# A change to a kernel

A Trainium2 kernel in raw Bass. Each change is traced through the code before it is run; then its result is given, and at the end why.

## The inputs

From the reference program:

~~~python
kernel_name = 'mk_dlrm_tower_d1_rec_r8_f5af3c'
~~~

The reference program's inputs, by name, type and shape:

~~~text
dense_ctx: float32 [2048, 16]
ids: int32 [2048, 27]
tbl_0: float32 [1000, 128]
tbl_1: float32 [1250, 128]
tbl_2: float32 [1000, 128]
tbl_3: float32 [1000, 128]
tbl_4: float32 [1250, 128]
tbl_5: float32 [1250, 128]
tbl_6: float32 [125000, 128]
tbl_7: float32 [12500, 128]
tbl_8: float32 [1250, 128]
tbl_9: float32 [12500, 128]
tbl_10: float32 [1250, 128]
tbl_11: float32 [1250, 128]
tbl_12: float32 [1250, 128]
tbl_13: float32 [1250, 128]
tbl_14: float32 [1250, 128]
tbl_15: float32 [12500, 128]
tbl_16: float32 [1000, 128]
tbl_17: float32 [12500, 128]
tbl_18: float32 [1000, 128]
tbl_19: float32 [12500, 128]
tbl_20: float32 [1000, 128]
tbl_21: float32 [1250, 128]
tbl_22: float32 [12500, 128]
tbl_23: float32 [1000, 128]
tbl_24: float32 [1000, 128]
tbl_25: float32 [1000, 128]
tbl_26: float32 [1000, 128]
W_top1: float32 [367, 512]
b_top1: float32 [512]
W_top2: float32 [512, 256]
b_top2: float32 [256]
W_top3: float32 [256, 1]
~~~

## The kernel

This version passes the check below.

~~~python
from contextlib import ExitStack
import numpy as np
import concourse.bass as bass
from concourse import mybir
F32 = mybir.dt.float32
F32R = mybir.dt.float32r
I32 = mybir.dt.int32
ALU = mybir.AluOpType
ACT = mybir.ActivationFunctionType
P = 128
B, NF, D, CTX = 2048, 27, 128, 16
H1, H2 = 512, 256
TILES = 2
PAIRS = B // (TILES * P)
W = TILES * P
SIZES = [1000, 1250, 1000, 1000, 1250, 1250, 125000, 12500, 1250, 12500, 1250, 1250, 1250, 1250,
         1250, 12500, 1000, 12500, 1000, 12500, 1000, 1250, 12500, 1000, 1000, 1000, 1000]
MM_ROWS, CH = 1000, 8
MP = MM_ROWS // CH
NM = 8
MM_TABLES = [f for f in range(NF) if SIZES[f] == MM_ROWS][:NM]
GATHERED = [f for f in range(NF) if f not in MM_TABLES]
NG = len(GATHERED)
SLOTS = GATHERED + MM_TABLES
PARTS = 2
STAGES = 4
OH = 4
LOOK_TABLES, TR_TABLES = 2, 4
TR = [range(a, min(a + TR_TABLES, NG)) for a in range(0, NG, TR_TABLES)]
NT = len(TR)
LATE = range(NM - TR_TABLES, NM)
class Jobs:
    def __init__(self, look, look_by_dve, tr):
        self.look, self.tr, self.all = look, tr, look + TILES * tr
        self.bank = [k % 2 for k in range(look)] + TILES * [0, 2, 3, 4, 5, 1][:tr]
        self.by_dve = look_by_dve + TILES * [k % 2 for k in range(tr)]
    def after_tile(self, t):
        return range(self.look + (t + 1) * self.tr)
ACT_ONEHOTS = (5, 7)
EVERY = Jobs(NM // LOOK_TABLES, [0, 1, 0, 0], NT)
FINAL = Jobs((NM - len(LATE)) // LOOK_TABLES, [0, 1], NT + 1)
DVE_JOBS = sum(EVERY.by_dve)
ACT_JOBS = EVERY.all - DVE_JOBS
NJ = NF - 1
Q, G = 4, 32
GS = 8
STEPS = G // GS
SHIFTS, RUN = NF // 2, 9
PAIRS_CH = SHIFTS * RUN
KCH = NF // RUN
CTX_CH = [P - PAIRS_CH, CTX - (P - PAIRS_CH), 0]
K1 = [PAIRS_CH + n for n in CTX_CH]
JEXT = NF + SHIFTS
SLOT = 32
GM = (Q - 1) * SLOT + NF
MLP_JOBS = 6
BANKS = 2
N1, N2 = H1 // P, H2 // P
LAST_LAYERS = [("z", 0), ("h1", 0), ("z", 1), ("h2", 0), ("h1", 1), ("y", 0), ("h2", 1), ("y", 1)]
def first_layer_rows():
    rows = []
    for c in range(KCH):
        for s in range(1, SHIFTS + 1):
            for r in range(RUN):
                i = c * RUN + r
                a, b = sorted((SLOTS[i], SLOTS[(i + s) % NF]))
                rows.append(b * (b - 1) // 2 + a)
        rows += [NF * (NF - 1) // 2 + sum(CTX_CH[:c]) + k for k in range(CTX_CH[c])]
    return rows
def dlrm_tower(nc, ids, ids_mm, ident_in, dense_ctx, tables, W1, b1, W2, b2, W3, out):
    with ExitStack() as ctx:
        def sb(name, shape, dt):
            return ctx.enter_context(nc.sbuf_tensor(name, shape, dt))
        def ps(name, shape):
            return ctx.enter_context(nc.psum_tensor(name, shape, F32))
        def sem(name):
            return ctx.enter_context(nc.semaphore(name))
        def sb_view(tile, first, dims, start=0, count=P):
            full = tile[:]
            pitch = full.ap[0][0]
            return bass.AP(full.tensor, start * pitch + first, [[pitch, count], *dims])
        ident = sb("ident", [P, P], F32)
        row_of = sb("row_of", [P, CH], F32)
        row_of_i = sb("row_of_i", [P, CH], I32)
        w1_sb = sb("w1_sb", [P, KCH, H1], F32)
        w2_sb = sb("w2_sb", [P, N1, H2], F32)
        w3_sb = sb("w3_sb", [P, N2], F32)
        b1_sb = sb("b1_sb", [P, N1], F32)
        b2_sb = sb("b2_sb", [P, N2], F32)
        parts = sb("parts", [P, NM, PARTS, CH * D], F32R)
        idx = sb("idx", [P, TILES, NF], I32)
        rows = sb("rows", [P, TILES, NG, D], F32)
        late_rows = sb("late_rows", [P, TILES, len(LATE), D], F32)
        ids_b = sb("ids_b", [P, NM, W], I32)
        ids_f = sb("ids_f", [P, NM, W], F32)
        onehot = sb("onehot", [P, OH, CH, W], F32R)
        embT = sb("embT", [P, TILES, P, SLOT], F32)
        blocks = sb("blocks", [P, TILES, NJ, G], F32)
        turned = sb("turned", [P, TILES, JEXT * 32], F32)
        z = sb("z", [P, TILES, KCH, P], F32)
        zT = sb("zT", [P, KCH, W], F32)
        h1 = sb("h1", [P, N1, W], F32)
        h2 = sb("h2", [P, N2, W], F32)
        y = sb("y", [1, W], F32)
        stage = [turned[:, t, 0:CH * D] for t in range(TILES)] + [
            sb_view(h1, 0, [[1, CH * D]]), sb_view(blocks, 0, [[1, CH * D]])]
        emb_ps = [ps(f"emb_ps{k}", [P, 512]) for k in range(2)]
        gram_ps = [ps(f"gram_ps{k}", [P, 2, 512]) for k in range(2)]
        mlp_ps = [ps(f"mlp_ps{k}", [P, 512]) for k in range(2)]
        s_const = sem("s_const")
        s_w1 = sem("s_w1")
        s_stage = [sem(f"s_stage{k}") for k in range(STAGES)]
        s_high = sem("s_high")
        s_low = sem("s_low")
        s_rowi = sem("s_rowi")
        s_row = sem("s_row")
        s_pad = sem("s_pad")
        s_idx = [sem(f"s_idx{t}") for t in range(TILES)]
        s_idsb = sem("s_idsb")
        s_ids_a = sem("s_ids_a")
        s_conv_a = sem("s_conv_a")
        s_ctx = sem("s_ctx")
        s_rows = [[sem(f"s_rows{t}_{k}") for k in range(NT)] for t in range(TILES)]
        s_late = [sem(f"s_late{t}") for t in range(TILES)]
        pool_waited = sem("pool_waited")
        sp_waited = sem("sp_waited")
        s_ids = sem("s_ids")
        s_onehot = sem("s_onehot")
        s_away = sem("s_away")
        onehot_act = sem("onehot_act")
        emb_filled = sem("emb_filled")
        emb_act = sem("emb_act")
        emb_dve = sem("emb_dve")
        gram_filled = sem("gram_filled")
        gram_dve = sem("gram_dve")
        gram_act = sem("gram_act")
        s_turned = sem("s_turned")
        s_ext = sem("s_ext")
        s_z = sem("s_z")
        mlp_filled = sem("mlp_filled")
        mlp_moved = sem("mlp_moved")
        s_out = sem("s_out")
        def past(eng, s, value):
            if not (isinstance(value, int) and value <= 0):
                eng.wait_ge(s, value)
        def sweep(eng, body):
            body(0, True, False)
            with eng.Fori(1, PAIRS - 1) as p:
                body(p, False, False)
            body(PAIRS - 1, False, True)
        def emb_bank(jobs, job):
            bank = jobs.bank[job]
            return emb_ps[bank][:] if bank < 2 else gram_ps[bank // 2 - 1][:, bank % 2, :]
        def wait_moved(eng, p, jobs, job):
            by_dve = sum(jobs.by_dve[:job + 1])
            if jobs.by_dve[job]:
                eng.wait_ge(emb_dve, p * DVE_JOBS + by_dve)
            else:
                eng.wait_ge(emb_act, p * ACT_JOBS + job + 1 - by_dve)
        def lookup_views(k):
            return (sb_view(embT, NG + LOOK_TABLES * k, [[1, LOOK_TABLES], [SLOT, W]]),
                    emb_ps[k % 2][:].rearrange("d (f b) -> d f b", f=LOOK_TABLES))
        def row_views(jobs, t, k):
            n, slot = (len(TR[k]), TR[k][0]) if k < NT else (len(LATE), NG + LATE[0])
            return (sb_view(embT, t * P * SLOT + slot, [[1, n], [SLOT, P]]),
                    emb_bank(jobs, jobs.look + t * jobs.tr + k)[:, 0:n * P].rearrange("d (f b) -> d f b", f=n))
        def block_views(t, s, q):
            src = gram_ps[s % 2][q * 32:q * 32 + NF, :, 0:4 * Q * NJ].rearrange("i h (g c) -> i h g c", g=4)
            return (sb_view(blocks, t * NJ * G + GS * s, [[4, 2], [1, 4], [G, NJ]], q * 32, NF),
                    src[:, :, :, q * NJ:(q + 1) * NJ])
        block = ctx.enter_context(nc.Block())
        @block.sync
        def _(sp):
            def load_ids(p):
                src = ids_mm[:, bass.ts(p, W)]
                sp.dma_start(ids_b[:], src.partition_broadcast(P)).then_inc(s_idsb, 16)
            def load_first_ids(a, b, landed):
                sp.dma_start(ids_b[:, a:b, :], ids_mm[a:b, 0:W].partition_broadcast(P)).then_inc(landed, 16)
            def load_idx(p, t):
                sp.dma_start(idx[:, t, :], ids[bass.ts(p * TILES + t, P), :]).then_inc(s_idx[t], 16)
            def load_table(k):
                src = tables[MM_TABLES[k]].rearrange("(p c) d -> p (c d)", c=CH)
                sp.dma_start(stage[k % STAGES][0:MP, :], src).then_inc(s_stage[k % STAGES], 16)
            def store_y(p):
                sp.dma_start(out[bass.ts(p, W), :].rearrange("n o -> o n"), y[:]).then_inc(s_out, 16)
            sp.sem_inc(s_out, 16)
            load_idx(0, 0)
            load_idx(0, 1)
            load_first_ids(0, 2, s_ids_a)
            load_table(0)
            load_table(1)
            load_first_ids(2, NM, s_idsb)
            load_table(2)
            load_table(3)
            for k in range(STAGES, NM):
                sp.wait_ge(s_high, k - STAGES + 1)
                sp.wait_ge(s_low, k - STAGES + 1)
                load_table(k)
            sp.dma_start(ident[:], ident_in).then_inc(s_const, 16)
            for c in range(KCH):
                at = sum(K1[:c])
                sp.dma_start(w1_sb[0:K1[c], c, :], W1[at:at + K1[c], :]).then_inc(s_w1, 16)
            sp.dma_start(w2_sb[:], W2.rearrange("(k p) n -> p k n", p=P)).then_inc(s_const, 16)
            with nc.allow_non_contiguous_dma(reason="short vectors, once"):
                sp.dma_start(w3_sb[:], W3.rearrange("(k p) n -> p (k n)", p=P)).then_inc(s_const, 16)
                sp.dma_start(b1_sb[:], b1.rearrange("(k p) -> p k", p=P)).then_inc(s_const, 16)
                sp.dma_start(b2_sb[:], b2.rearrange("(k p) -> p k", p=P)).then_inc(s_const, 16)
            def body(p, first, last):
                if not last:
                    sp.wait_ge(s_ids, p + 1)
                    load_ids(p + 1)
                if first:
                    sp.wait_ge(s_pad, 1)
                past(sp, mlp_filled, (p - 1) * MLP_JOBS + TILES)
                src = dense_ctx[bass.ts(p, W), :].rearrange("(t p) c -> p t c", p=P)
                for c in range(KCH):
                    if CTX_CH[c]:
                        at = sum(CTX_CH[:c])
                        sp.dma_start(z[:, :, c, PAIRS_CH:PAIRS_CH + CTX_CH[c]], src[:, :, at:at + CTX_CH[c]]
                                     ).then_inc(s_ctx, 16)
                if not last:
                    for t in range(TILES):
                        for k in range(NT):
                            sp.wait_ge(s_rows[t][k], (p + 1) * 16 * len(TR[k]))
                            sp.sem_inc(sp_waited, 1)
                        load_idx(p + 1, t)
                if not first:
                    sp.wait_ge(mlp_moved, BANKS + p * MLP_JOBS)
                    store_y(p - 1)
            sweep(sp, body)
            sp.wait_ge(mlp_moved, BANKS + (PAIRS - 1) * MLP_JOBS + len(LAST_LAYERS))
            store_y(PAIRS - 1)
            sp.wait_ge(s_out, (PAIRS + 1) * 16)
        @block.gpsimd
        def _(pool):
            pool.iota(row_of_i[:], [[1, CH]], base=0, channel_multiplier=CH).then_inc(s_rowi, 1)
            def body(p, first, last):
                for t in range(TILES):
                    pool.wait_ge(s_idx[t], (p + 1) * 16)
                    for k in range(NT):
                        past(pool, emb_filled, (p - 1) * EVERY.all + EVERY.look + t * NT + k + 1)
                        pool.sem_inc(pool_waited, 1)
                        for n in TR[k]:
                            f = GATHERED[n]
                            pool.indirect_dma_start(rows[:, t, n, :], None, tables[f],
                                                    bass.IndirectOffsetOnAxis(idx[:, t, f:f + 1], 0)
                                                    ).then_inc(s_rows[t][k], 16)
                    if last:
                        for n, f in enumerate(LATE):
                            g = MM_TABLES[f]
                            pool.indirect_dma_start(late_rows[:, t, n, :], None, tables[g],
                                                    bass.IndirectOffsetOnAxis(idx[:, t, g:g + 1], 0)
                                                    ).then_inc(s_late[t], 16)
            sweep(pool, body)
        @block.scalar
        def _(act):
            def split_high(k):
                act.wait_ge(s_stage[k % STAGES], 16 * (k // STAGES + 1))
                nc.scalar.activation(parts[0:MP, k, 0, :], stage[k % STAGES][0:MP, :], ACT.Copy).then_inc(s_high, 1)
            def make_onehot(f):
                act.wait_ge(s_row, 1)
                act.wait_ge(s_ids, 1)
                act.wait_ge(emb_filled, (f - OH) // LOOK_TABLES + 1)
                for c in range(CH):
                    nc.scalar.activation(onehot[:, f % OH, c, :], ids_f[:, f, :], ACT.Abs,
                                         bias=row_of[:, c:c + 1], scale=-1.0).then_inc(s_away, 1)
                act.wait_ge(s_away, CH * (ACT_ONEHOTS.index(f) + 1))
                nc.scalar.activation(onehot[:, f % OH], onehot[:, f % OH].bitcast(F32), ACT.Relu,
                                     bias=1.0, scale=-1.0).then_inc(onehot_act, 1)
            def move_lookup(p, k):
                act.wait_ge(emb_filled, p * EVERY.all + k + 1)
                nc.scalar.activation(*lookup_views(k), ACT.Copy).then_inc(emb_act, 1)
            def move_rows(p, jobs, t, k):
                act.wait_ge(emb_filled, p * EVERY.all + jobs.look + t * jobs.tr + k + 1)
                nc.scalar.activation(*row_views(jobs, t, k), ACT.Copy).then_inc(emb_act, 1)
            def move_z(p, t):
                act.wait_ge(mlp_filled, p * MLP_JOBS + t + 1)
                nc.scalar.activation(zT[:, :, t * P:(t + 1) * P],
                                     mlp_ps[t][:, 0:KCH * P].rearrange("k (c b) -> k c b", c=KCH),
                                     ACT.Copy).then_inc(mlp_moved, 1)
            def bias_relu(dst, bias, p, job, ns):
                act.wait_ge(mlp_filled, p * MLP_JOBS + job + 1)
                for m, n in enumerate(ns):
                    last = nc.scalar.activation(dst[:, n, :], mlp_ps[job % 2][:, m * W:(m + 1) * W], ACT.Relu,
                                                bias=bias[:, n:n + 1])
                last.then_inc(mlp_moved, 1)
            def move_y(p):
                act.wait_ge(mlp_filled, (p + 1) * MLP_JOBS)
                act.wait_ge(s_out, (p + 1) * 16)
                nc.scalar.activation(y[:], mlp_ps[1][0:1, 0:W], ACT.Copy).then_inc(mlp_moved, 1)
            def keep_blocks(p, t, s):
                step = t * STEPS + s
                act.wait_ge(gram_filled, p * TILES * STEPS + step + 1)
                past(act, s_turned, (p - 1) * TILES + t + 1)
                for q in range(Q):
                    last = nc.scalar.activation(*block_views(t, s, q), ACT.Copy)
                last.then_inc(gram_act, 1)
            def last_layers(kind, t):
                job = LAST_LAYERS.index((kind, t))
                act.wait_ge(mlp_filled, (PAIRS - 1) * MLP_JOBS + job + 1)
                src, cols = mlp_ps[job % 2], bass.ts(t, P)
                if kind == "z":
                    done = nc.scalar.activation(zT[:, :, cols], src[:, 0:KCH * P].rearrange("k (c b) -> k c b", c=KCH),
                                                ACT.Copy)
                elif kind == "y":
                    if t == 0:
                        act.wait_ge(s_out, PAIRS * 16)
                    done = nc.scalar.activation(y[:, cols], src[0:1, 0:P], ACT.Copy)
                else:
                    dst, bias, count = (h1, b1_sb, N1) if kind == "h1" else (h2, b2_sb, N2)
                    for n in range(count):
                        done = nc.scalar.activation(dst[:, n, cols], src[:, bass.ts(n, P)], ACT.Relu,
                                                    bias=bias[:, n:n + 1])
                done.then_inc(mlp_moved, 1)
            def layers(p, step):
                if step == 0:
                    move_z(p, 1)
                elif step == 1:
                    act.wait_ge(s_const, 16 * 5)
                    bias_relu(h1, b1_sb, p, 2, (0, 1))
                    bias_relu(h1, b1_sb, p, 3, (2, 3))
                elif step == 2:
                    bias_relu(h2, b2_sb, p, 4, (0, 1))
                else:
                    move_y(p)
            act.sem_inc(mlp_moved, BANKS)
            for k in range(NM):
                if k == ACT_ONEHOTS[0]:
                    make_onehot(k)
                    move_lookup(0, 0)
                split_high(k)
            make_onehot(ACT_ONEHOTS[1])
            def body(p, first, last):
                jobs = FINAL if last else EVERY
                for k in range(EVERY.look):
                    if k < jobs.look and not jobs.by_dve[k] and not (first and k == 0):
                        move_lookup(p, k)
                    if not first and k < 2:
                        layers(p - 1, k)
                for t in range(TILES):
                    for k in range(jobs.tr):
                        if not jobs.by_dve[jobs.look + t * jobs.tr + k]:
                            move_rows(p, jobs, t, k)
                    if not first:
                        layers(p - 1, 2 + t)
                    for s in range(1, STEPS, 2):
                        if last and t and s == STEPS - 1:
                            last_layers("z", 0)
                        keep_blocks(p, t, s)
                if not last:
                    move_z(p, 0)
            sweep(act, body)
            for kind, t in LAST_LAYERS[1:]:
                last_layers(kind, t)
        @block.vector
        def _(dve):
            def split_low(k):
                dve.wait_ge(s_stage[k % STAGES], 16 * (k // STAGES + 1))
                dve.wait_ge(s_high, k + 1)
                nc.vector.tensor_tensor(parts[0:MP, k, 1, :], stage[k % STAGES][0:MP, :],
                                        parts[0:MP, k, 0, :].bitcast(F32), ALU.subtract).then_inc(s_low, 1)
            def convert_ids(p):
                dve.wait_ge(s_idsb, (p + 1) * 16)
                past(dve, s_onehot, p * NM - len(ACT_ONEHOTS))
                if isinstance(p, int) and p == 1:
                    dve.wait_ge(onehot_act, len(ACT_ONEHOTS))
                nc.vector.tensor_copy(ids_f[:], ids_b[:]).then_inc(s_ids, 1)
                dve.wait_ge(s_ids, p + 1)
            def make_onehot(p, k):
                if k >= OH:
                    dve.wait_ge(emb_filled, p * EVERY.all + (k - OH) // LOOK_TABLES + 1)
                else:
                    past(dve, emb_filled, (p - 1) * EVERY.all + (k + NM - OH) // LOOK_TABLES + 1)
                for c in range(CH):
                    last = nc.vector.tensor_scalar(onehot[:, k % OH, c, :], ids_f[:, k, :], row_of[:, c:c + 1], None,
                                                   ALU.is_equal)
                last.then_inc(s_onehot, 1)
            def move_lookup(p, k):
                dve.wait_ge(emb_filled, p * EVERY.all + k + 1)
                nc.vector.tensor_copy(*lookup_views(k)).then_inc(emb_dve, 1)
            def move_rows(p, jobs, t, k):
                dve.wait_ge(emb_filled, p * EVERY.all + jobs.look + t * jobs.tr + k + 1)
                nc.vector.tensor_copy(*row_views(jobs, t, k)).then_inc(emb_dve, 1)
            def keep_blocks(p, t, s):
                step = t * STEPS + s
                dve.wait_ge(gram_filled, p * TILES * STEPS + step + 1)
                for q in range(Q):
                    last = nc.vector.tensor_copy(*block_views(t, s, q))
                last.then_inc(gram_dve, 1)
            def turn(p, t):
                dve.wait_ge(gram_dve, (p * TILES + t + 1) * (STEPS // 2))
                dve.wait_ge(gram_act, (p * TILES + t + 1) * (STEPS // 2))
                past(dve, s_z, (p - 1) * TILES + t + 1)
                nc.vector.transpose(turned[:, t, 0:NJ * G], blocks[:, t, :, :].rearrange("p j g -> p (j g)")
                                    ).then_inc(s_turned, 1)
                dve.wait_ge(s_turned, p * TILES + t + 1)
                nc.vector.tensor_copy(turned[:, t, NF * 32:], turned[:, t, 0:SHIFTS * 32]).then_inc(s_ext, 1)
                base = t * JEXT * 32
                nc.vector.tensor_copy(sb_view(turned, base + NJ * 32 + NJ - SHIFTS, [[1, SHIFTS]]),
                                      sb_view(turned, base + (NJ - SHIFTS) * 32 + NJ, [[32, SHIFTS]])
                                      ).then_inc(s_ext, 1)
                dve.wait_ge(s_ext, (p * TILES + t + 1) * 2)
                past(dve, mlp_filled, (p - 1) * MLP_JOBS + t + 1)
                src = sb_view(turned, t * JEXT * 32 + 32, [[33 * RUN, KCH], [32, SHIFTS], [33, RUN]])
                dst = z[:, t, :, 0:PAIRS_CH].rearrange("b c (s r) -> b c s r", r=RUN)
                nc.vector.tensor_copy(dst, src).then_inc(s_z, 1)
            dve.memset(z[:, :, 1:, PAIRS_CH:], 0.0).then_inc(s_pad, 1)
            dve.wait_ge(s_rowi, 1)
            nc.vector.tensor_copy(row_of[:], row_of_i[:]).then_inc(s_row, 1)
            dve.memset(embT[:, :, :, NF:], 0.0).then_inc(s_pad, 1)
            dve.wait_ge(s_ids_a, 16)
            nc.vector.tensor_copy(ids_f[:, 0:2, :], ids_b[:, 0:2, :]).then_inc(s_conv_a, 1)
            dve.wait_ge(s_row, 1)
            dve.wait_ge(s_conv_a, 1)
            make_onehot(0, 0)
            split_low(0)
            make_onehot(0, 1)
            split_low(1)
            dve.wait_ge(s_idsb, 16)
            nc.vector.tensor_copy(ids_f[:, 2:, :], ids_b[:, 2:, :]).then_inc(s_ids, 1)
            dve.wait_ge(s_ids, 1)
            for k in range(2, NM):
                if k >= OH:
                    split_low(k)
                if k not in ACT_ONEHOTS:
                    make_onehot(0, k)
                if k < OH:
                    split_low(k)
                if k == LOOK_TABLES * 2:
                    move_lookup(0, 1)
            dve.wait_ge(s_low, NM)
            dve.memset(blocks[:], 0.0).then_inc(s_pad, 1)
            def body(p, first, last):
                jobs = FINAL if last else EVERY
                for k in range(EVERY.look):
                    if k < jobs.look and jobs.by_dve[k] and not first:
                        move_lookup(p, k)
                    if last:
                        continue
                    if not first and (k + 1) * LOOK_TABLES <= NM - OH:
                        for f in range(k * LOOK_TABLES, (k + 1) * LOOK_TABLES):
                            make_onehot(p, OH + f)
                    if k == 1:
                        convert_ids(p + 1)
                    if k == 2 and not first:
                        make_onehot(p + 1, 0)
                        make_onehot(p + 1, 1)
                for t in range(TILES):
                    for k in range(jobs.tr):
                        if jobs.by_dve[jobs.look + t * jobs.tr + k]:
                            move_rows(p, jobs, t, k)
                    if t:
                        turn(p, 0)
                    for s in range(0, STEPS, 2):
                        keep_blocks(p, t, s)
                        if first:
                            make_onehot(p + 1, (t * STEPS + s) // 2)
                        elif not last and s == 0:
                            make_onehot(p + 1, 2 + t)
                turn(p, 1)
            sweep(dve, body)
        @block.tensor
        def _(pe):
            def bank_free(p, jobs, job):
                bank = jobs.bank[job]
                if bank >= 2:
                    t = (job - jobs.look) // jobs.tr
                    past(pe, (gram_dve, gram_act)[bank // 2 - 1], (p * TILES + t) * (STEPS // 2))
                    return
                before = [j for j in range(job) if jobs.bank[j] == bank]
                if before:
                    wait_moved(pe, p, jobs, before[-1])
                elif not (isinstance(p, int) and p == 0):
                    wait_moved(pe, p - 1, EVERY, max(j for j in range(EVERY.all) if EVERY.bank[j] == bank))
            def lookup(p, k):
                bank_free(p, EVERY, k)
                for m in range(LOOK_TABLES):
                    f = k * LOOK_TABLES + m
                    if isinstance(p, int) and p == 0:
                        pe.wait_ge(s_high, f + 1)
                        if f in ACT_ONEHOTS:
                            pe.wait_ge(onehot_act, ACT_ONEHOTS.index(f) + 1)
                        else:
                            pe.wait_ge(s_onehot, sum(k not in ACT_ONEHOTS for k in range(f + 1)))
                    else:
                        pe.wait_ge(s_onehot, p * NM - len(ACT_ONEHOTS) + f + 1)
                    for part in range(PARTS):
                        if part and isinstance(p, int) and p == 0:
                            pe.wait_ge(s_low, f + 1)
                        for c in range(CH):
                            last = nc.tensor.matmul(emb_ps[k % 2][:, m * W:(m + 1) * W],
                                                    parts[0:MP, f, part, c * D:(c + 1) * D],
                                                    onehot[0:MP, f % OH, c, :],
                                                    start=(c == 0 and part == 0),
                                                    stop=(c == CH - 1 and part == PARTS - 1))
                last.then_inc(emb_filled, 1)
            def transpose_rows(p, jobs, t, k):
                job = jobs.look + t * jobs.tr + k
                bank_free(p, jobs, job)
                if k < NT:
                    pe.wait_ge(s_rows[t][k], (p + 1) * 16 * len(TR[k]))
                    gathered = [rows[:, t, n, :] for n in TR[k]]
                else:
                    pe.wait_ge(s_late[t], 16 * len(LATE))
                    gathered = [late_rows[:, t, n, :] for n in range(len(LATE))]
                for m, table_rows in enumerate(gathered):
                    done = nc.tensor.transpose(emb_bank(jobs, job)[:, m * P:(m + 1) * P], table_rows, ident[:])
                done.then_inc(emb_filled, 1)
            def gram(p, t, s):
                step = t * STEPS + s
                past(pe, (gram_dve, gram_act)[s % 2], p * (TILES * STEPS // 2) + step // 2)
                for g in range(GS):
                    four = embT[:, t, (GS * s + g) * Q:(GS * s + g + 1) * Q, :]
                    last = nc.tensor.matmul(gram_ps[s % 2][0:GM, g // 4, (g % 4) * Q * NJ:(g % 4 + 1) * Q * NJ],
                                            four.rearrange("d q f -> d (q f)")[:, 0:GM], four[:, :, 0:NJ],
                                            start=True, stop=True)
                last.then_inc(gram_filled, 1)
            def transpose_z(p, t):
                pe.wait_ge(s_z, p * TILES + t + 1)
                pe.wait_ge(s_ctx, (p + 1) * 16 * sum(n > 0 for n in CTX_CH))
                pe.wait_ge(mlp_moved, p * MLP_JOBS + t + 1)
                for c in range(KCH):
                    last = nc.tensor.transpose(mlp_ps[t][:, c * P:(c + 1) * P], z[:, t, c, :], ident[:])
                last.then_inc(mlp_filled, 1)
            def layers(p, step):
                base = p * MLP_JOBS
                if step == 0:
                    transpose_z(p, 1)
                elif step == 1:
                    pe.wait_ge(s_w1, 16 * KCH)
                    pe.wait_ge(s_const, 16 * 5)
                    for job in (2, 3):
                        pe.wait_ge(mlp_moved, BANKS + base + 2)
                        for m in range(2):
                            n = 2 * (job - 2) + m
                            for c in range(KCH):
                                last = nc.tensor.matmul(mlp_ps[job % 2][:, m * W:(m + 1) * W],
                                                        w1_sb[0:K1[c], c, n * P:(n + 1) * P], zT[0:K1[c], c, :],
                                                        start=(c == 0), stop=(c == KCH - 1))
                        last.then_inc(mlp_filled, 1)
                elif step == 2:
                    pe.wait_ge(mlp_moved, BANKS + base + 4)
                    for m in range(N2):
                        for n in range(N1):
                            last = nc.tensor.matmul(mlp_ps[0][:, m * W:(m + 1) * W],
                                                    w2_sb[:, n, m * P:(m + 1) * P], h1[:, n, :],
                                                    start=(n == 0), stop=(n == N1 - 1))
                    last.then_inc(mlp_filled, 1)
                else:
                    pe.wait_ge(mlp_moved, BANKS + base + 5)
                    for m in range(N2):
                        last = nc.tensor.matmul(mlp_ps[1][0:1, 0:W], w3_sb[:, m:m + 1], h2[:, m, :],
                                                start=(m == 0), stop=(m == N2 - 1))
                    last.then_inc(mlp_filled, 1)
            def last_layers(kind, t):
                job, cols = LAST_LAYERS.index((kind, t)), bass.ts(t, P)
                dst = mlp_ps[job % 2]
                source = {"h1": "z", "h2": "h1", "y": "h2"}.get(kind)
                before = max(job - BANKS, LAST_LAYERS.index((source, t)) if source else job - BANKS)
                pe.wait_ge(mlp_moved, BANKS + (PAIRS - 1) * MLP_JOBS + before + 1)
                if kind == "z":
                    pe.wait_ge(s_z, (PAIRS - 1) * TILES + t + 1)
                    if t == 0:
                        pe.wait_ge(s_ctx, PAIRS * 16 * sum(n > 0 for n in CTX_CH))
                    for c in range(KCH):
                        done = nc.tensor.transpose(dst[:, c * P:(c + 1) * P], z[:, t, c, :], ident[:])
                elif kind == "h1":
                    for n in range(N1):
                        for c in range(KCH):
                            done = nc.tensor.matmul(dst[:, bass.ts(n, P)], w1_sb[0:K1[c], c, n * P:(n + 1) * P],
                                                    zT[0:K1[c], c, cols], start=(c == 0), stop=(c == KCH - 1))
                elif kind == "h2":
                    for m in range(N2):
                        for n in range(N1):
                            done = nc.tensor.matmul(dst[:, bass.ts(m, P)], w2_sb[:, n, m * P:(m + 1) * P],
                                                    h1[:, n, cols], start=(n == 0), stop=(n == N1 - 1))
                else:
                    for m in range(N2):
                        done = nc.tensor.matmul(dst[0:1, 0:P], w3_sb[:, m:m + 1], h2[:, m, cols],
                                                start=(m == 0), stop=(m == N2 - 1))
                done.then_inc(mlp_filled, 1)
            def body(p, first, last):
                jobs = FINAL if last else EVERY
                for k in range(EVERY.look):
                    if k < jobs.look:
                        lookup(p, k)
                    if not first and k < 2:
                        layers(p - 1, k)
                if first:
                    pe.wait_ge(s_const, 16 * 5)
                    pe.wait_ge(s_pad, 3)
                for t in range(TILES):
                    for k in range(jobs.tr):
                        transpose_rows(p, jobs, t, k)
                    if not first:
                        layers(p - 1, 2 + t)
                    wait_moved(pe, p, jobs, max(j for j in jobs.after_tile(t) if jobs.by_dve[j]))
                    wait_moved(pe, p, jobs, max(j for j in jobs.after_tile(t) if not jobs.by_dve[j]))
                    for s in range(STEPS):
                        if last and t and s == STEPS - 1:
                            last_layers("z", 0)
                        gram(p, t, s)
                if not last:
                    transpose_z(p, 0)
            sweep(pe, body)
            for kind, t in LAST_LAYERS[1:]:
                last_layers(kind, t)
def kernel(**inputs):
    import concourse.bacc as bacc
    from concourse.bass_utils import run_bass_kernel_spmd
    nc = bacc.Bacc("TRN2", target_bir_lowering=False, num_devices=1)
    arrays = {}
    def give(name, a):
        a = np.ascontiguousarray(a)
        arrays[name] = a
        return nc.dram_tensor(name, a.shape, mybir.dt.from_np(a.dtype), kind="ExternalInput").ap()
    ids_in = np.asarray(inputs["ids"]).reshape(B // P, Q, G, NF).transpose(0, 2, 1, 3).reshape(B, NF)
    ids = give("in_ids", ids_in)
    ids_mm = give("in_ids_mm", ids_in[:, MM_TABLES].T)
    ident = give("in_ident", np.eye(P, dtype=np.float32))
    dense_ctx = give("in_dense_ctx", inputs["dense_ctx"])
    tables = [give(f"in_tbl_{f}", inputs[f"tbl_{f}"]) for f in range(NF)]
    W1 = give("in_W_top1", np.asarray(inputs["W_top1"])[first_layer_rows()])
    b1, W2, b2, W3 = (give(f"in_{n}", inputs[n]) for n in ("b_top1", "W_top2", "b_top2", "W_top3"))
    out = nc.dram_tensor("out", (B, 1), F32, kind="ExternalOutput").ap()
    dlrm_tower(nc, ids, ids_mm, ident, dense_ctx, tables, W1, b1, W2, b2, W3, out)
    r = run_bass_kernel_spmd(nc, [arrays], core_ids=[0])
    return r.results[0]["out"]
~~~

## The check

Each version is built for the chip and then run in the instruction-level simulator with its race detector on. The run must end, and the outputs must be finite and agree with the reference within bounds. A version can fail by a data race, a semaphore race, a deadlock, NaN or inf, wrong values, a read of memory that it has not written, or a refusal by the build. The simulator fills memory that was never written with NaN and refuses most reads of bytes that still belong to an earlier tile.

## Change 1, to the kernel above

~~~diff
--- before.py
+++ after.py
@@ -139,6 +139,7 @@
         s_z = sem("s_z")
         mlp_filled = sem("mlp_filled")
         mlp_moved = sem("mlp_moved")
+        relu_dve = sem("relu_dve")
         s_out = sem("s_out")
         def past(eng, s, value):
             if not (isinstance(value, int) and value <= 0):
@@ -168,6 +169,8 @@
             src = gram_ps[s % 2][q * 32:q * 32 + NF, :, 0:4 * Q * NJ].rearrange("i h (g c) -> i h g c", g=4)
             return (sb_view(blocks, t * NJ * G + GS * s, [[4, 2], [1, 4], [G, NJ]], q * 32, NF),
                     src[:, :, :, q * NJ:(q + 1) * NJ])
+        def last_bank(kind):
+            return emb_ps[kind == "h2"]
         block = ctx.enter_context(nc.Block())
         @block.sync
         def _(sp):
@@ -308,7 +311,7 @@
                     done = nc.scalar.activation(y[:, cols], src[0:1, 0:P], ACT.Copy)
                 else:
                     dst, bias, count = (h1, b1_sb, N1) if kind == "h1" else (h2, b2_sb, N2)
-                    for n in range(count):
+                    for n in range(count // 2 if t else count):
                         done = nc.scalar.activation(dst[:, n, cols], src[:, bass.ts(n, P)], ACT.Relu,
                                                     bias=bias[:, n:n + 1])
                 done.then_inc(mlp_moved, 1)
@@ -459,6 +462,14 @@
                             make_onehot(p + 1, 2 + t)
                 turn(p, 1)
             sweep(dve, body)
+            cols = bass.ts(TILES - 1, P)
+            for kind, dst, bias, count in (("h1", h1, b1_sb, N1), ("h2", h2, b2_sb, N2)):
+                job = LAST_LAYERS.index((kind, TILES - 1))
+                dve.wait_ge(mlp_filled, (PAIRS - 1) * MLP_JOBS + job + 1)
+                for n in range(count // 2, count):
+                    done = nc.vector.tensor_scalar(dst[:, n, cols], last_bank(kind)[:, bass.ts(n, P)],
+                                                   bias[:, n:n + 1], 0.0, ALU.add, ALU.max)
+                done.then_inc(relu_dve, 1)
         @block.tensor
         def _(pe):
             def bank_free(p, jobs, job):
@@ -555,9 +566,13 @@
             def last_layers(kind, t):
                 job, cols = LAST_LAYERS.index((kind, t)), bass.ts(t, P)
                 dst = mlp_ps[job % 2]
+                def bank(n, count):
+                    return last_bank(kind) if t and n >= count // 2 else dst
                 source = {"h1": "z", "h2": "h1", "y": "h2"}.get(kind)
                 before = max(job - BANKS, LAST_LAYERS.index((source, t)) if source else job - BANKS)
                 pe.wait_ge(mlp_moved, BANKS + (PAIRS - 1) * MLP_JOBS + before + 1)
+                if t and kind in ("h2", "y"):
+                    pe.wait_ge(relu_dve, 1 if kind == "h2" else 2)
                 if kind == "z":
                     pe.wait_ge(s_z, (PAIRS - 1) * TILES + t + 1)
                     if t == 0:
@@ -567,12 +582,12 @@
                 elif kind == "h1":
                     for n in range(N1):
                         for c in range(KCH):
-                            done = nc.tensor.matmul(dst[:, bass.ts(n, P)], w1_sb[0:K1[c], c, n * P:(n + 1) * P],
+                            done = nc.tensor.matmul(bank(n, N1)[:, bass.ts(n, P)], w1_sb[0:K1[c], c, n * P:(n + 1) * P],
                                                     zT[0:K1[c], c, cols], start=(c == 0), stop=(c == KCH - 1))
                 elif kind == "h2":
                     for m in range(N2):
                         for n in range(N1):
-                            done = nc.tensor.matmul(dst[:, bass.ts(m, P)], w2_sb[:, n, m * P:(m + 1) * P],
+                            done = nc.tensor.matmul(bank(m, N2)[:, bass.ts(m, P)], w2_sb[:, n, m * P:(m + 1) * P],
                                                     h1[:, n, cols], start=(n == 0), stop=(n == N1 - 1))
                 else:
                     for m in range(N2):
@@ -591,8 +606,10 @@
                     pe.wait_ge(s_pad, 3)
                 for t in range(TILES):
                     for k in range(jobs.tr):
+                        if last and t and k == NT:
+                            layers(p - 1, 3)
                         transpose_rows(p, jobs, t, k)
-                    if not first:
+                    if not first and not (last and t):
                         layers(p - 1, 2 + t)
                     wait_moved(pe, p, jobs, max(j for j in jobs.after_tile(t) if jobs.by_dve[j]))
                     wait_moved(pe, p, jobs, max(j for j in jobs.after_tile(t) if not jobs.by_dve[j]))
~~~

### Trace

1. The hunks, in order.
- New semaphore `relu_dve`.
- New `last_bank(kind)`: `emb_ps[0]` for "h1", `emb_ps[1]` for "h2".
- ACT `last_layers`: for t=1 it covers n in 0..1 (h1) and n=0 (h2).
- DVE tail: two groups of `tensor_scalar` read `last_bank`, write `h1[:, 2:4, 128:256]` and `h2[:, 1, 128:256]`, wait on `mlp_filled` and increment `relu_dve`.
- PE `last_layers`: the upper half of the t=1 outputs goes to `last_bank`, with new waits on `relu_dve`.
- PE body: in the last pair, `layers(p - 1, 3)` moves ahead of `transpose_rows(p, jobs, 1, NT)`.

2. Constants. PAIRS=8, so the last p is 7. Sizes of 1000 stand at f=0,2,3,16,18,20,23,24,25,26, and eight are taken, so NG=19 and NT=5.
- EVERY: look=4, tr=5, all=14, by_dve=[0,1,0,0]+2×[0,1,0,1,0], DVE_JOBS=5, ACT_JOBS=9.
- FINAL: look=2, tr=6, all=14, bank=[0,1, 0,2,3,4,5,1, 0,2,3,4,5,1], by_dve=[0,1, 0,1,0,1,0,1, 0,1,0,1,0,1].
- Tile 1 of the last pair holds jobs 8..13. Job 8 uses `emb_ps[0]` and is moved by ACT. Job 13 uses `emb_ps[1]` and is moved by DVE.

3. Does the moved `layers(6, 3)` deadlock? PE now runs transposes 8..12, then `layers(6,3)`, then transpose 13.
- `layers(6,3)` waits for `mlp_moved >= 2+36+5 = 43`. ACT starts at 2, adds 36 for pairs 0..5, and its fifth increment of pair 6 is `bias_relu(h2, ..., 4, ...)` in `layers(6,2)`, giving 43.
- ACT issues that in tile 0 of p=7, after `move_rows` of jobs 2, 4, 6. It needs `mlp_filled >= 41`, which PE's own `layers(6,2)` gives in tile 0. All of this precedes tile 1.
- Transpose 13 calls `bank_free`, bank 1, `before[-1]=7`, a DVE job: `emb_dve >= 35+4 = 39`. DVE meets this in tile 0.
- ACT in tile 1 moves jobs 8, 10, 12 (`emb_filled >= 98+12+1 = 111`, given before the moved call), then `move_y(6)` waits for `mlp_filled >= 42`, which the moved matmuls supply.
- No wait points forward to something PE issues later, so no cycle forms.

4. Does the call still run exactly once per pair? `if last and t and k == NT` is true once, because FINAL has k in 0..5. `not (last and t)` suppresses only the old call for t=1 of the last pair, and `layers(6,2)` at t=0 stays. In p=1..6 `last` is False and k reaches only 4. No `mlp_filled` increment lies between the new and old position, since transpose 13 increments `emb_filled`. The count is 42 after this call, as the tail's base `(PAIRS - 1) * MLP_JOBS` requires.

5. Is `mlp_ps[1]` free for the earlier write? Its last reader is `bias_relu(h1, ..., 3, ...)`, increment 42, and the wait for 43 lies beyond it. The operand `h2` of pair 6 is written by the group that gives 43. The wait line travels with the call, so both orders hold.

6. Tail numbering: z0=0, h1_0=1, z1=2, h2_0=3, h1_1=4, y0=5, h2_1=6, y1=7. PE raises `mlp_filled` to 43..50 and ACT raises `mlp_moved` to 45..52. Each ACT job still has at least one activation (4//2=2, 2//2=1), so `done.then_inc(mlp_moved, 1)` fires and SP's final wait `2+42+8 = 52` is met.

7. Can job 4 overwrite `emb_ps[0]` while job 8's rows are still being moved? Job 4 writes columns 256..511 of that bank. Before the grams of tile 1, PE runs `wait_moved` for the largest non-DVE job in `after_tile(1)`, which is 12: by_dve sum over jobs 0..12 is 6, so `emb_act >= 63+13-6 = 70`. ACT's FINAL jobs are 0,2,4,6,8,10,12, seven increments on 63. Job 8 is the 68th, below 70. The wait precedes job 4 in PE's stream, so the read has completed.

8. Can job 6 overwrite `emb_ps[1]` under job 13's move? The other `wait_moved` is for job 13: `emb_dve >= 35+7 = 42`, the seventh DVE move of the pair, which is job 13 itself. That line orders the read before the write to columns 128..255.

9. Accumulation bits. In job 4 the groups n=2 and n=3 each open with `start=(c == 0)` and run c=0..2 before the next opens. The Trainium skill, "PSUM — Partial Sum Buffer", states that a first matmul clears the bits of its bank but not the data, and warns against two groups open at once in one bank and quadrant. Here n=2 is closed before n=3 starts, so its sums stay. Job 6 has one group, m=1, in `emb_ps[1]`.

10. DVE reads. For h1, job=4, `mlp_filled >= 47`, the increment on job 4's last matmul (n=3, c=2). The Trainium skill, "TensorE: Matmul & The Clock Gate", states that matmuls start and end in program order, so n=2 is complete too. DVE reads `bass.ts(2,P)` and `bass.ts(3,P)`, the columns PE wrote. For h2, job=6, `mlp_filled >= 49`, and it reads `ts(1,P)` of `emb_ps[1]`, written by m=1.

11. Bank conflicts in the tail. While DVE reads `emb_ps[0]`, ACT reads `mlp_ps[0]` (job 4) and PE writes `mlp_ps[1]` (job 5). PE's job 6 waits for `relu_dve >= 1` and for `mlp_moved >= 2+42+4+1 = 49`, ACT's job 4, then writes `mlp_ps[0]` and `emb_ps[1]`. While DVE reads `emb_ps[1]`, ACT reads `mlp_ps[0]`. Job 7 writes `mlp_ps[1]` after `mlp_moved >= 51`. No two engines share a bank at once.

12. SBUF writes by DVE.
- `h1[:, 2:4, 128:256]` was last read by `layers(6,2)` (increment 41) and last written by ACT at increment 42, which PE's wait for 43 covers. DVE's wait for 47 follows both.
- `h2[:, 1, 128:256]` was last read by `layers(6,3)` (increment 42), below 49.
- ACT writes n=0,1 of h1 and n=0 of h2 in these columns, and job 5 reads `h2` columns 0..127, all disjoint bytes.
- Readers: job 6 reads all four n of h1 after both of its waits, and job 7 reads both m of h2 after `relu_dve >= 2`.
- The increment rides on the last of the two h1 instructions of one in-order queue, and the two write disjoint slices.

13. `relu_dve` has one incrementer with values 1 and 2, each tied to one group. DVE's group 1 needs only job 4, and group 2 needs job 6, which needs group 1. The chain is acyclic. DVE's neighbour `turn(7,1)` touches `turned` and `z` only.

14. Operands. Each instruction has one fp32 PSUM tensor input, an SBUF output, a [P,1] fp32 pointer scalar and an immediate, with add then max giving relu(x+bias). DVE has no direct wait on `s_const`, but PE waits `s_const >= 80` in pair 0, and DVE's wait on `mlp_filled` follows from PE's later matmuls, so the bias loads are ordered transitively. `emb_ps[kind == "h2"]` indexes a list with a bool, which is valid. No memory is added.

15. Weighing. No fault was followed to a failure. The riskiest new access is PE's write into `emb_ps[0]` at job 4 against ACT's move of job 8, closed by the `wait_moved` for `emb_act >= 70`. Next is DVE's bias read, closed through `mlp_filled >= 47`. The version should build, finish and match the reference.

Verdict before the run: it passes the check (chance of passing: 90 in 100).

### Result

The version passed the check.

## Why change 1 passed

A near version failed with a data race:

~~~text
PsumBankConflict: PSUM bank conflict (core 0): Activation READ(mlp_ps0) and the earlier DVE READ(mlp_ps0) both use PSUM bank 6, partitions 0-31, and nothing orders them: the earlier instruction is DVE instruction #721 and engine Activation is only synchronized with DVE instructions through #719.
[cut]
~~~

From that version to this one:

~~~diff
--- before.py
+++ after.py
@@ -170,4 +170,6 @@
             return (sb_view(blocks, t * NJ * G + GS * s, [[4, 2], [1, 4], [G, NJ]], q * 32, NF),
                     src[:, :, :, q * NJ:(q + 1) * NJ])
+        def last_bank(kind):
+            return emb_ps[kind == "h2"]
         block = ctx.enter_context(nc.Block())
         @block.sync
@@ -466,5 +468,5 @@
                 dve.wait_ge(mlp_filled, (PAIRS - 1) * MLP_JOBS + job + 1)
                 for n in range(count // 2, count):
-                    done = nc.vector.tensor_scalar(dst[:, n, cols], mlp_ps[job % 2][:, bass.ts(n, P)],
+                    done = nc.vector.tensor_scalar(dst[:, n, cols], last_bank(kind)[:, bass.ts(n, P)],
                                                    bias[:, n:n + 1], 0.0, ALU.add, ALU.max)
                 done.then_inc(relu_dve, 1)
@@ -565,4 +567,6 @@
                 job, cols = LAST_LAYERS.index((kind, t)), bass.ts(t, P)
                 dst = mlp_ps[job % 2]
+                def bank(n, count):
+                    return last_bank(kind) if t and n >= count // 2 else dst
                 source = {"h1": "z", "h2": "h1", "y": "h2"}.get(kind)
                 before = max(job - BANKS, LAST_LAYERS.index((source, t)) if source else job - BANKS)
@@ -579,10 +583,10 @@
                     for n in range(N1):
                         for c in range(KCH):
-                            done = nc.tensor.matmul(dst[:, bass.ts(n, P)], w1_sb[0:K1[c], c, n * P:(n + 1) * P],
+                            done = nc.tensor.matmul(bank(n, N1)[:, bass.ts(n, P)], w1_sb[0:K1[c], c, n * P:(n + 1) * P],
                                                     zT[0:K1[c], c, cols], start=(c == 0), stop=(c == KCH - 1))
                 elif kind == "h2":
                     for m in range(N2):
                         for n in range(N1):
-                            done = nc.tensor.matmul(dst[:, bass.ts(m, P)], w2_sb[:, n, m * P:(m + 1) * P],
+                            done = nc.tensor.matmul(bank(m, N2)[:, bass.ts(m, P)], w2_sb[:, n, m * P:(m + 1) * P],
                                                     h1[:, n, cols], start=(n == 0), stop=(n == N1 - 1))
                 else:
~~~

The weak place is the new tail, where ACT and DVE split the evacuation of jobs 4 and 6. Both engines wait on the same values, `mlp_filled >= 42+4+1 = 47` and `42+6+1 = 49`, and neither waits on the other, so their reads can overlap.

In the near version DVE read `mlp_ps[job % 2]`, which is `mlp_ps[0]` for both jobs, the tensor ACT reads as `src`. The message names that pair: an Activation read and a DVE read of `mlp_ps0` in bank 6 with nothing ordering them. It does not name the job; job 4 is likely, as the first shared one. The columns were disjoint (0..255 against 256..511 in job 4), which does not help. The deciding rule is in the Trainium skill, "PSUM — Partial Sum Buffer": two engines on one bank and quadrant at once collide, read against read included. The message agrees.

Here `bank(n, count)` sends the upper half to `last_bank(kind)` and DVE reads it there, so ACT alone reads `mlp_ps[0]`, as before the change. The borrowed banks are free through PE's two `wait_moved` calls ahead of tile 1's grams: `emb_act >= 70` covers job 8's move (the 68th) and `emb_dve >= 42` covers job 13's. A chip run of either version: not run.

The trace in hindsight. Step 11 decided it, placing DVE on `emb_ps[0]` and `emb_ps[1]` while ACT reads `mlp_ps[0]`; steps 7 and 8 freed those banks with 70 and 42. One slip stands in step 13: `turn` also reads `blocks`, so it does not touch `turned` and `z` only; the new tail touches none of the three, so nothing rests on it. Step 11 gave no source for the bank rule, which the near version's message shows the checker enforces for two readers. The pass settles, for the simulator, that the bias reads of step 14, ordered through PE's `s_const` wait and `mlp_filled`, raise no race, and that the `tensor_scalar` with add and max builds.

To carry over. When the evacuation of one PSUM result is split between ScalarE and VectorE behind the same semaphore value, check that the two halves lie in different banks (or quadrants), since disjoint columns do not separate them. Then find the wait that orders each borrowed bank's last reader before the new matmul.
